# Rescheduling the weight-sum preparation in the feed-forward phase: sum blocks, scratch copies, the low-part flag and the first weight-set loads

A Trainium2 kernel in raw Bass, reviewed for correctness before it was run.

## The reference

~~~python
import numpy as np
import jax
import jax.numpy as jnp
def _softmax(x, axis=-1):
    return jax.nn.softmax(x, axis=axis)
def _gelu(x):
    return jax.nn.gelu(x, approximate=True)
def _silu(x):
    return jax.nn.silu(x)
def _sigmoid(x):
    return jax.nn.sigmoid(x)
def _layernorm(x, axis=-1, eps=1e-05):
    m = jnp.mean(x, axis=axis, keepdims=True)
    v = jnp.var(x, axis=axis, keepdims=True)
    return (x - m) / jnp.sqrt(v + eps)
def _scatter_add(tgt, idx, src, axis=0):
    return tgt.at[idx].add(src)
def _segment_sum(src, seg, n):
    return jax.ops.segment_sum(src, seg, n)
kernel_name = 'mk_decoder_preln_d1_seqx_r4_41ae4d'
def setup_inputs(seed: int=0):
    np.random.seed(seed)
    _w = jnp.asarray
    def _rec_inputs():
        import jax
        import jax.numpy as jnp
        _rk = jax.random.key(seed)
        x = -0.0003929 + 0.9999 * jax.random.normal(jax.random.fold_in(_rk, 1), (8, 512, 256), jnp.float32)
        _lenS = 512 - jax.random.randint(jax.random.fold_in(_rk, 7), (8,), 0, max(1, 512 // 4) + 1, jnp.int32)
        _lenS2 = 64 - jax.random.randint(jax.random.fold_in(_rk, 8), (8,), 0, max(1, 64 // 4) + 1, jnp.int32)
        _ctx_1024P = jax.random.normal(jax.random.fold_in(_rk, 11), (8, 16, 256), jnp.float32)
        _ctx_1024c = jax.random.dirichlet(jax.random.fold_in(_rk, 511), 0.3 * jnp.ones((16,), jnp.float32), (8, 64))
        _ctx_1024t = jnp.einsum('bsk,bkd->bsd', _ctx_1024c, _ctx_1024P)
        _ctx_1024t = _ctx_1024t * jax.lax.rsqrt(jnp.mean(jnp.square(_ctx_1024t)) + 1e-12) * 0.953939
        ctx_1024 = 2.81802e-05 + 1.00001 * (_ctx_1024t + 0.3 * jax.random.normal(jax.random.fold_in(_rk, 611), (8, 64, 256), jnp.float32))
        _validS = jnp.arange(512)[None, :] < _lenS[:, None]
        _validS2 = jnp.arange(64)[None, :] < _lenS2[:, None]
        _causal = jnp.tril(jnp.ones((512, 512), dtype=bool))
        mask_SxS2_ik1 = jnp.where(jnp.broadcast_to(_validS2[0:1, :], (512, 64)), 1, 0).astype(jnp.int32)
        return (x, ctx_1024, mask_SxS2_ik1)
    x, ctx_1024, mask_SxS2_ik1 = _rec_inputs()
    def _L0_attn_setup():
        import jax, jax.numpy as jnp
        import numpy as np
        import math
        B, T, C = (4, 512, 256)
        H, DQK, DV = (16, 64, 64)
        key = jax.random.key(seed)
        k1, k2, k3, k4, k5 = jax.random.split(key, 5)
        x_q = jax.random.normal(k1, (B, T, C), dtype=jnp.float32)
        w_q = jax.random.normal(k2, (H, DQK, C), dtype=jnp.float32) / math.sqrt(C)
        w_k = jax.random.normal(k3, (H, DQK, C), dtype=jnp.float32) / math.sqrt(C)
        w_v = jax.random.normal(k4, (H, DV, C), dtype=jnp.float32) / math.sqrt(C)
        w_o = jax.random.normal(k5, (DV * H, C), dtype=jnp.float32) / math.sqrt(C)
        return {'x_q': x_q, 'w_q': w_q, 'w_k': w_k, 'w_v': w_v, 'w_o': w_o}
    _L0_attn_all = _L0_attn_setup()
    _L0_attn_in = {k: v for k, v in _L0_attn_all.items() if k in ('w_q', 'w_k', 'w_v', 'w_o')}
    del _L0_attn_all
    def _L0_xattn_setup():
        import jax, jax.numpy as jnp
        import numpy as np
        B, N, M, D_MODEL, D_K, D_V = (8, 512, 512, 256, 256, 256)
        NEG = -1000000000.0
        key = jax.random.key(seed)
        ks = jax.random.split(key, 10)
        s = 1.0 / np.sqrt(D_MODEL)
        return {'querys': jax.random.normal(ks[0], (B, N, D_MODEL), jnp.float32), 'keys': jax.random.normal(ks[1], (B, M, D_MODEL), jnp.float32), 'values': jax.random.normal(ks[2], (B, M, D_MODEL), jnp.float32), 'mask': jax.random.randint(ks[3], (N, M), 0, 2, jnp.int32), 'Wq': jax.random.normal(ks[4], (D_K, D_MODEL), jnp.float32) * s, 'bq': jnp.zeros((D_K,), jnp.float32), 'Wk': jax.random.normal(ks[5], (D_K, D_MODEL), jnp.float32) * s, 'bk': jnp.zeros((D_K,), jnp.float32), 'Wv': jax.random.normal(ks[6], (D_V, D_MODEL), jnp.float32) * s, 'bv': jnp.zeros((D_V,), jnp.float32)}
    _L0_xattn_all = _L0_xattn_setup()
    _L0_xattn_in = {k: v for k, v in _L0_xattn_all.items() if k in ('Wq', 'bq', 'Wk', 'bk', 'Wv', 'bv')}
    del _L0_xattn_all
    def _L0_ffn_setup():
        import jax, jax.numpy as jnp
        import numpy as np
        D_IN, D_HID = (256, 1024)
        def _ternary(key, shape):
            return jax.random.randint(key, shape, -1, 2).astype(jnp.float32)
        def _tlin(x, w, s):
            return jnp.einsum('bsi,oi->bso', x, w) * s
        key = jax.random.key(seed)
        ks = jax.random.split(key, 12)
        inv = lambda fan: 1.0 / np.sqrt(fan).astype(np.float32)
        return {'x': jax.random.normal(ks[0], (4, 512, D_IN), dtype=jnp.float32), 'w1_w': _ternary(ks[1], (D_HID, D_IN)), 'w1_s': jax.random.uniform(ks[2], (D_HID,), dtype=jnp.float32) * inv(D_IN), 'w2_w': _ternary(ks[3], (D_HID, D_IN)), 'w2_s': jax.random.uniform(ks[4], (D_HID,), dtype=jnp.float32) * inv(D_IN), 'h1_w': _ternary(ks[5], (D_HID, D_HID)), 'h1_s': jax.random.uniform(ks[6], (D_HID,), dtype=jnp.float32) * inv(D_HID), 'h2_w': _ternary(ks[7], (D_HID, D_HID)), 'h2_s': jax.random.uniform(ks[8], (D_HID,), dtype=jnp.float32) * inv(D_HID), 'w3_w': _ternary(ks[9], (D_IN, D_HID)), 'w3_s': jax.random.uniform(ks[10], (D_IN,), dtype=jnp.float32) * inv(D_HID)}
    _L0_ffn_all = _L0_ffn_setup()
    _L0_ffn_in = {k: v for k, v in _L0_ffn_all.items() if k in ('w1_w', 'w1_s', 'w2_w', 'w2_s', 'h1_w', 'h1_s', 'h2_w', 'h2_s', 'w3_w', 'w3_s')}
    del _L0_ffn_all
    return {'x': x, 'ctx_1024': ctx_1024, 'mask_SxS2_ik1': mask_SxS2_ik1, 'L0_attn_w_q': _L0_attn_in['w_q'], 'L0_attn_w_k': _L0_attn_in['w_k'], 'L0_attn_w_v': _L0_attn_in['w_v'], 'L0_attn_w_o': _L0_attn_in['w_o'], 'L0_xattn_Wq': _L0_xattn_in['Wq'], 'L0_xattn_bq': _L0_xattn_in['bq'], 'L0_xattn_Wk': _L0_xattn_in['Wk'], 'L0_xattn_bk': _L0_xattn_in['bk'], 'L0_xattn_Wv': _L0_xattn_in['Wv'], 'L0_xattn_bv': _L0_xattn_in['bv'], 'L0_ffn_w1_w': _L0_ffn_in['w1_w'], 'L0_ffn_w1_s': _L0_ffn_in['w1_s'], 'L0_ffn_w2_w': _L0_ffn_in['w2_w'], 'L0_ffn_w2_s': _L0_ffn_in['w2_s'], 'L0_ffn_h1_w': _L0_ffn_in['h1_w'], 'L0_ffn_h1_s': _L0_ffn_in['h1_s'], 'L0_ffn_h2_w': _L0_ffn_in['h2_w'], 'L0_ffn_h2_s': _L0_ffn_in['h2_s'], 'L0_ffn_w3_w': _L0_ffn_in['w3_w'], 'L0_ffn_w3_s': _L0_ffn_in['w3_s']}
def reference(x, ctx_1024, mask_SxS2_ik1, L0_attn_w_q, L0_attn_w_k, L0_attn_w_v, L0_attn_w_o, L0_xattn_Wq, L0_xattn_bq, L0_xattn_Wk, L0_xattn_bk, L0_xattn_Wv, L0_xattn_bv, L0_ffn_w1_w, L0_ffn_w1_s, L0_ffn_w2_w, L0_ffn_w2_s, L0_ffn_h1_w, L0_ffn_h1_s, L0_ffn_h2_w, L0_ffn_h2_s, L0_ffn_w3_w, L0_ffn_w3_s):
    import jax
    import jax.numpy as jnp
    def _L0_attn_ref(x_q, w_q, w_k, w_v, w_o):
        import jax, jax.numpy as jnp
        import numpy as np
        import math
        B, T, C = (4, 512, 256)
        H, DQK, DV = (16, 64, 64)
        q = jnp.einsum('ntc,hdc->nhtd', x_q, w_q)
        k = jnp.einsum('ntc,hdc->nhtd', x_q, w_k)
        v = jnp.einsum('ntc,hdc->nhtd', x_q, w_v)
        a = jnp.einsum('nhtd,nhsd->nhts', q, k) / math.sqrt(q.shape[3])
        t = a.shape[2]
        causal_forbidden = jnp.arange(t)[:, None] < jnp.arange(t)[None, :]
        a = jnp.where(causal_forbidden[None, None], -jnp.inf, a)
        a = jax.nn.softmax(a, axis=3)
        y = jnp.einsum('nhts,nhsd->nthd', a, v).reshape(a.shape[0], t, -1)
        return y @ w_o
    def _L0_xattn_ref(querys, keys, values, mask, Wq, bq, Wk, bk, Wv, bv):
        import jax, jax.numpy as jnp
        import numpy as np
        B, N, M, D_MODEL, D_K, D_V = (8, 512, 512, 256, 256, 256)
        NEG = -1000000000.0
        q = querys @ Wq.T + bq
        k = keys @ Wk.T + bk
        v = values @ Wv.T + bv
        scores = jnp.einsum('bnd,bmd->bnm', q, k)
        scores = jnp.where(mask[None, :, :] == 0, NEG, scores)
        weights = jax.nn.softmax(scores, axis=2)
        out = jnp.einsum('bnm,bmd->bnd', weights, v)
        return out
    def _L0_ffn_ref(x, w1_w, w1_s, w2_w, w2_s, h1_w, h1_s, h2_w, h2_s, w3_w, w3_s):
        import jax, jax.numpy as jnp
        import numpy as np
        D_IN, D_HID = (256, 1024)
        def _ternary(key, shape):
            return jax.random.randint(key, shape, -1, 2).astype(jnp.float32)
        def _tlin(x, w, s):
            return jnp.einsum('bsi,oi->bso', x, w) * s
        h = jax.nn.silu(_tlin(x, w1_w, w1_s)) * _tlin(x, w2_w, w2_s)
        h = jax.nn.gelu(_tlin(h, h1_w, h1_s), approximate=False)
        h = jax.nn.gelu(_tlin(h, h2_w, h2_s), approximate=False)
        return _tlin(h, w3_w, w3_s)
    x = x + _L0_attn_ref(_layernorm(x, axis=-1), L0_attn_w_q, L0_attn_w_k, L0_attn_w_v, L0_attn_w_o)
    x = x + _L0_xattn_ref(_layernorm(x, axis=-1), ctx_1024, ctx_1024, mask_SxS2_ik1, L0_xattn_Wq, L0_xattn_bq, L0_xattn_Wk, L0_xattn_bk, L0_xattn_Wv, L0_xattn_bv)
    x = x + _L0_ffn_ref(_layernorm(x, axis=-1), L0_ffn_w1_w, L0_ffn_w1_s, L0_ffn_w2_w, L0_ffn_w2_s, L0_ffn_h1_w, L0_ffn_h1_s, L0_ffn_h2_w, L0_ffn_h2_s, L0_ffn_w3_w, L0_ffn_w3_s)
    return x
_drawn_inputs = setup_inputs
def setup_inputs(seed=0):
    import zlib
    import numpy as np
    out = dict(_drawn_inputs(seed))
    spreads = {'L0_xattn_bq': (0.0, 0.1), 'L0_xattn_bk': (0.0, 0.1), 'L0_xattn_bv': (0.0, 0.1)}
    factors = {}
    for name, (base, spread) in spreads.items():
        noise = np.random.default_rng([zlib.crc32(name.encode()), seed]).standard_normal(out[name].shape)
        drawn = base * np.exp(spread * noise) if base else spread * noise
        out[name] = jnp.asarray(drawn.astype(out[name].dtype))
    for name, factor in factors.items():
        out[name] = (out[name] * factor).astype(out[name].dtype)
    return out
~~~

## The kernel before

This version passed the check below.

Parts that the change does not touch are left out, as marked.

~~~python
import concourse.bass as bass
from concourse import mybir
from contextlib import ExitStack
B, T, C, H = 8, 512, 256, 16
NT = 4
NEG = -1e30
EPS = 1e-5
NG, NP = B * H, B * H // 2
FIRST_BYTE = 16512
class Waits:
    def __init__(self, e):
        self.e, self.at = e, {}
    def wait_ge(self, sem, n):
        if n > self.at.get(sem.name, 0):
            self.at[sem.name] = n
            self.e.wait_ge(sem, n)
HEAD = {
    "PE": """
        idle.0 rows.0.0 rows.0.1 idle.1 v.0 k.0 q.0 k.1 v.1 v.2 S.0.3 S.0.2 S.0.1 q.1 v.3 S.1.3 S.1.2 k.2 T.0.2
        v.4 T.0.1 T.0.0 S.1.1 q.2 k.3 AV.0.0 AV.0.1 S.2.3 T.1.2 S.2.2 q.3 T.1.1 S.2.1 T.1.0 k.4 q.4 v.5 S.3.3
        S.3.2 AV.1.0 AV.1.1 T.2.0 T.2.2 v.6 v.7 T.2.1 S.3.1 AV.2.0 S.4.3 AV.2.1 O.1 T.3.2 S.4.2 T.3.0 S.4.1
        T.3.1 k.5 q.5 AV.3.0 AV.3.1 O.2 S.5.3 S.5.2 T.4.2 T.4.0 k.6 rows.1.0 T.4.1 S.5.1 AV.4.0 rows.1.1 q.6
# ... lines 23 to 53 left out
BATCH = {
# ... lines 55 to 100 left out
TAIL = {
    "PE": """
# ... lines 103 to 109 left out
        S.63.3 S.63.2 xv.0 xv.1 xf.0 xf.1 T.62.1 S.63.1 T.62.0 xc xs.0 AV.62.0 O.61 AV.62.1 T.63.0 T.63.2 xpt.0
        T.63.1 O.62 xo.0.0 xo.0.1 AV.63.0 AV.63.1 xv.2 xv.3 xt.0.1.0 xt.0.1.1 ft.2 O.63 O.64 g.0.0 u.0.0 g.0.1
        u.0.1 g.0.2 u.0.2 g.0.3 u.0.3 g.0.4 u.0.4 g.0.5 u.0.5 g.0.6 u.0.6 g.0.7 u.0.7 ft.3""",
    "ACT": """
        yo.52.0 e.53.1.0 e.53.0.1 yo.52.1 e.53.0.0 vh.56 ph.53.2.0 ph.53.2.1 e.54.3.0 kh.55 e.54.2.0 vh.57
# ... lines 115 to 134 left out
    "DVE": """
# ... lines 136 to 143 left out
        pl.57.2.1 pl.57.2.0 m.58.3.0 m.58.2.1 m.58.2.0 m.58.0.0 m.58.0.1 m.58.3.1 pl.57.0.1 m.58.1.0 pl.57.0.0
        m.58.1.1 pl.57.1.1 vl.61 pl.57.1.0 r.58.2 ys.57.0 kl.59 ql.59 r.58.0 ys.57.1 os.56 pl.58.2.1 pl.58.2.0
        m.59.3.0 m.59.3.1 m.59.2.1 m.59.1.0 m.59.0.1 m.59.0.0 m.59.2.0 pl.58.0.0 pl.58.0.1 vl.62 m.59.1.1 bqa
        vl.63 kl.60 pl.58.1.1 pl.58.1.0 r.59.2 r.59.0 mask ys.58.0 ql.60 ys.58.1 os.57 pl.59.2.1 pl.59.2.0
        m.60.3.0 m.60.3.1 pl.59.0.0 m.60.2.0 pl.59.0.1 m.60.1.0 m.60.2.1 m.60.1.1 m.60.0.0 m.60.0.1 kl.61 r.60.2
        pl.59.1.1 ql.61 pl.59.1.0 r.60.0 os.58 ys.59.0 m.61.3.0 m.61.2.0 m.61.2.1 m.61.1.1 m.61.1.0 m.61.3.1
        m.61.0.1 m.61.0.0 pl.60.2.1 pl.60.2.0 ys.59.1 kl.62 pl.60.0.1 pl.60.0.0 pl.60.1.0 pl.60.1.1 r.61.2
        xtl.0.0.0 ql.62 ys.60.0 r.61.0 ys.60.1 xtl.0.0.1 os.59 pl.61.2.1 pl.61.2.0 m.62.3.0 m.62.2.1 m.62.3.1
        m.62.2.0 fl.0 pl.61.0.0 m.62.0.0 os.60 fl.1 pl.61.1.1 m.62.1.0 pl.61.0.1 kl.63 r.62.2 m.62.1.1 fl.2
        ql.63 m.62.0.1 ys.61.0 fl.3 xka.0 pl.61.1.0 bql xkl.0 r.62.0 xka.1 fl.4 ys.61.1 xkl.1 pl.62.2.0 m.63.2.0
        m.63.2.1 m.63.3.1 pl.62.2.1 xva.0 xva.1 m.63.3.0 xfl.0 fl.5 r.63.2 xfl.1 m.63.1.0 pl.62.1.0 m.63.1.1
        pl.62.0.0 pl.62.1.1 m.63.0.0 pl.62.0.1 m.63.0.1 fl.6 xvl.0 r.63.0 xs1.0 xs2.0 xs3.0 xs4.0 os.61 ys.62.0
        xvl.1 xr.0 ys.62.1 pl.63.0.0 pl.63.2.1 xpl.0 pl.63.0.1 pl.63.1.0 pl.63.1.1 xoa.0.0 os.62 fl.7 pl.63.2.0
        xoa.0.1 lsum.0.1 ys.63.0 fl.8 xva.2 ys.63.1 lnorm.0.1 xva.3 flag.2 fl.9 xtl.0.1.0 xtl.0.1.1 fl.10 fm.2
        fl.11 xvl.2 xvl.3 os.63 os.64 hm.0.0 hm.0.1 hl.0.0 hm.0.2 hl.0.1 hm.0.3 hl.0.2 hl.0.3 hm.0.4 fl.12
        hl.0.4 hm.0.5 lsum.1.0 flag.3 hl.0.5 fm.3 hm.0.6 hm.0.7 lnorm.1.0 hl.0.6 hl.0.7 fl.13 fl.14 fl.15 fl.16""",
    "POOL": """
        yl.51 n.53.3.1 n.53.2.0 n.53.3.0 n.53.2.1 lpow.0.0 yh.52 n.53.1.1 n.53.1.0 n.53.0.1 yl.52 n.53.0.0
        n.54.3.0 n.54.2.1 n.54.3.1 n.54.2.0 n.54.0.0 n.54.1.1 n.54.0.1 n.54.1.0 yh.53 yl.53 n.55.3.1 n.55.2.1
        n.55.3.0 n.55.0.1 n.55.1.0 n.55.1.1 n.55.0.0 yh.54 yl.54 n.55.2.0 n.56.2.1 n.56.3.1 n.56.3.0 n.56.2.0
        n.56.1.1 n.56.0.0 n.56.0.1 n.56.1.0 yh.55 yl.55 n.57.2.1 n.57.2.0 n.57.3.0 n.57.3.1 n.57.1.0 n.57.0.0
        n.57.0.1 yh.56 yl.56 n.57.1.1 n.58.3.0 n.58.2.0 n.58.3.1 n.58.2.1 n.58.0.0 n.58.1.0 yh.57 yl.57 n.58.0.1
        n.58.1.1 n.59.3.0 n.59.2.0 n.59.2.1 n.59.0.1 n.59.3.1 n.59.1.0 n.59.0.0 yh.58 yl.58 n.59.1.1 n.60.2.1
        n.60.3.0 n.60.2.0 n.60.3.1 n.60.0.0 n.60.1.1 n.60.0.1 n.60.1.0 yh.59 yl.59 n.61.3.1 n.61.2.0 n.61.2.1
        n.61.3.0 n.61.0.0 n.61.0.1 n.61.1.1 n.61.1.0 yh.60 yl.60 n.62.2.1 n.62.3.0 n.62.2.0 n.62.3.1 n.62.0.1
        n.62.1.0 n.62.0.0 n.62.1.1 yh.61 yl.61 n.63.2.1 pz n.63.3.1 n.63.3.0 n.63.2.0 n.63.1.1 n.63.0.1 n.63.0.0
        n.63.1.0 yh.62 yl.62 lpow.0.1 yh.63 yl.63 hh.0.0 hh.0.2 hh.0.4 lpow.1.0""",
    "SP": """
        xload.0 st.6 mb ld.0 ld.1 ld.2 ld.3 ld.6 ld.5 ld.4 ld.7 ld.8 ld.9 ld.10 ld.11 ld.13 ld.14 st.7 ld.12
        ld.15 xload.1 ld.16""",
}
def steps(text):
    return [(k, *map(int, a)) for k, *a in (t.split(".") for t in text.split())]
def batch(engine, c):
    out = []
    for t in BATCH[engine].split():
        kind, lag, *a = t.split(":")
        if kind in ("ls", "lc", "rs", "ln0", "ln2", "tt2", "rows", "rows_high", "rows_low"):
            n, end = c + int(lag), B
        else:
            n, end = 8 * c + 6 + int(lag), NP + (kind in ("O", "os"))
        if n < end:
            out.append((kind, n, *map(int, a)))
    return out
BY_BLOCK = 2
SUM_H = {3: "sumld", 5: "sums", 6: "sumst", 7: "sumlook"}
def later():
    ln = ("lsum", "lpow", "lnorm")
    def xs(b):
        return [(f"xs{k}", b) for k in range(1, 5)] + [("xe", b), ("xr", b)]
    def xt(b, which):
        return [(k, b, which, j) for k in ("xt", "xth", "xtl")[b >= BY_BLOCK:] for j in range(2)]
    def norm(b, which):
        return [(k, b, which) for k in ln] + [("tv" if which else "tt", b)] * (b >= BY_BLOCK)
    def xpt(b):
        return [("xpt", b), ("xph", b), ("xpl", b)]
    def xo(b):
        return [(k, b, tt) for k in ("xo", "xoa") for tt in range(2)] + [("xst", b)] + norm(b, 1)
    def also(b, at):
        n = b + 1
        out = []
        if n < B:
            first = 1 if b == 0 else 0
            if at == (("h", 0) if b == 0 else ("w", 7)):
                out += xt(n, 0)
            if at == ("h", first):
                out += [("xs", n), ("xsc", n), ("xd", n), ("xsr", n)]
            if at == ("h", 0):
                out.append(("xload2", n))
            if at == ("h", first + 1):
                out += xs(n)
            if at == ("h", first + 2):
                out += xpt(n)
            if at == ("h", first + 3):
                out += xo(n)
            if at == ("h", 6):
                out += xt(n, 1)
        if at == ("h", 7) and b + 2 < B:
            out += norm(b + 2, 0) + [("td", b + 2)]
            if b + 3 < B:
                out.append(("xload", b + 3))
        return out
    o = [("s3",), ("xload", 2)]
    o.insert(0, ("xst", 0))
    look = 0
    for b in range(B):
        if b == B - 1:
            o.append(("flag", 1))
        if b:
            for m in range(8):
                o += [(k, b, m) for k in ("g", "u", "silu", "hm")]
                if b == B - 1 and m == 2:
                    o += [("ft", 1), ("fm", 1)]
                if m:
                    o += [("hh", b, m - 1), ("hl", b, m - 1)]
                if b == B - 1 and m in (3, 5):
                    o.append(("w3", m // 2 - 1))
                if (b, m) == (1, 0):
                    o.append(("sumcp",))
                if b < 7 and m in (2, 5):
                    o.append(("sumld" if m == 2 else "sums", b))
                if b == B - 1 and m == 5:
                    o += [("src", 0, "11"), ("wld", 0)]
            o += [("hh", b, 7), ("hl", b, 7)] + also(b, ("w", 7))
        if b == B - 1:
            loads = [("src", 0, "21"), ("wld", 1), ("src", 0, "12"), ("src", 0, "22")] + [("wld", i) for i in range(2, 6)]
        for m in range(8):
            if (b, m) == (0, 0):
                o += [("h", 0, 0)] + also(0, ("h", 0)) + [("gelu", 0, 0), ("hst", 0, 0), ("big", 15)]
            elif (b, m) == (0, 1):
                o += [("h", 0, 1)] + also(0, ("h", 1)) + [("gelu", 0, 1), ("hst", 0, 1), ("big", 16)]
            elif (b, m) == (0, 3):
                o += [("h", 0, 3), ("ft", 0), ("fm", 0), ("gelu", 0, 3), ("hst", 0, 3)] + also(0, ("h", 3))
            else:
                o += [(k, b, m) for k in ("h", "gelu", "hst")] + also(b, ("h", m))
            if b == 0 and m == 2:
                o.append(("flag", 0))
            if 0 < b < 6 and m < 2:
                o.append(("look", 2 * b - 2 + m))
            if (0 < b < 6 and m == 0) or (b < 5 and m == 2):
                o.append(("lookld", look))
                look += 1
            if 1 <= b < 7 and m in (0, 5):
                o.append(("sumst" if m == 0 else "sumlook", b))
            if b in (0, 6) and m in SUM_H:
                o.append((SUM_H[m], b and 7))
            if b == B - 1:
                o.append(loads[m])
                if 1 < m < 6:
                    o += [(k, 0, 0, m - 2) for k in ("oh", "ol")]
                if m == 6:
                    o += [("tsum", 0, j, k) for j in range(3) for k in range(4)]
    o.append(("use", 1))
    o.append(("wld", 6))
    for p in range(B // 2):
        o += pair(p)
    return o
PRODUCTS = 7
QUARTER = {1: 0, 4: 1, 5: 2, 6: 3}
def pair(p):
    o = []
    last = p == B // 2 - 1
    def after(i, m):
        if i == 0:
            return [("s1", p, m)]
        if i == 1:
            return [("c11", p, m)]
        return [(("u2", "u3", "c21", "c22", "c12")[i - 2], p, m)]
    def split(q, m):
        return [("ge", p, q, m)] * (q > 0) + [("Gh", p, q, m), ("Gl", p, q, m)]
    for i in range(PRODUCTS):
        new = (p, i + 1) if i < PRODUCTS - 1 else (p + 1, 0)
        for m in range(4):
            o.append(("prod", p, i, m))
            if new[0] < B // 2:
                o += [("oh", *new, m), ("ol", *new, m)]
            if m:
                o += after(i, m - 1)
            if m > 1 and i in QUARTER:
                o += split(QUARTER[i], m - 2)
        o += after(i, 3)
        if i in QUARTER:
            o += split(QUARTER[i], 2) + split(QUARTER[i], 3)
        if i == 0:
            if p:
                o += [("go", p - 1, 3), ("of", 2 * p - 1), ("xg", 2 * p + 1)]
            o += [("tsum", p, 3, k) for k in range(4)]
        if i == 2:
            o.append(("go", p, 0))
            if p == 0:
                o += [("xg", 0), ("xg", 1)]
        if 2 <= i <= 5 and not last:
            o.append(("src", p + 1, ("11", "12", "22", "21")[i - 2]))
        if i == 5:
            if not last:
                o += [("tsum", p + 1, j, k) for j in range(3) for k in range(4)]
            o += [("go", p, 1), ("of", 2 * p)]
            if not last:
                o.append(("xg", 2 * p + 2))
    o.append(("go", p, 2))
    if last:
        o += [("go", p, 3), ("of", 2 * p + 1)]
    return o
LOOP = range(6)
ORDER = {engine: steps(HEAD[engine]) + [i for c in LOOP for i in batch(engine, c)] + steps(TAIL[engine])
# ... lines 329 to 331 left out
def counted(engine, *kinds):
    seq = [i for i in ORDER[engine] if i[0] in kinds]
    return {i[1:] if len(kinds) == 1 else i: n + 1 for n, i in enumerate(seq)}
def program(nc, A, out):
    RMAX = bass.bass_isa.ReduceOp.max
    f32, f32r, i32 = mybir.dt.float32, mybir.dt.float32r, mybir.dt.int32
    ACT, ALU, AX = mybir.ActivationFunctionType, mybir.AluOpType, mybir.AxisListType
    root = ExitStack()
    x1_d = nc.dram_tensor("x1_scratch", (B, T, C), f32, kind="Internal").ap()
    x2_d = nc.dram_tensor("x2_scratch", (B, T, C), f32, kind="Internal").ap()
    xt_d = nc.dram_tensor("xt_scratch", (B, 4, 128, 256), f32, kind="Internal").ap()
    xa_d = nc.dram_tensor("xa_scratch", (B, 4, 128, 256), f32, kind="Internal").ap()
    ws_d = nc.dram_tensor("ws_scratch", (7, 128, 2048), f32, kind="Internal").ap()
    h_d = nc.dram_tensor("h_scratch", (B, 8, 128, T), f32, kind="Internal").ap()
# ... lines 346 to 349 left out
    def sem(name):
        return root.enter_context(nc.semaphore(name))
    def at(kb, name, shape, dt=f32):
        return nc.alloc_sbuf_tensor_at(name, shape, dt, offset=FIRST_BYTE + round(1024 * kb))
    psum = [root.enter_context(nc.psum_tensor(f"bank{i}", [128, 512], f32)) for i in range(8)]
# ... lines 355 to 364 left out
    L = 1.65625
    Wq = at(L, "Wq", [128, 2, 2, 1024], f32r)
    Wk = at(L + 16, "Wk", [128, 2, 2, 1024], f32r)
    Wv = at(L + 32, "Wv", [128, 2, 2, 1024], f32r)
    Vb = [at(L + k, f"V{i}", [128, NT, 4, 256], f32r) for i, k in enumerate((48, 148))]
    XTb = [at(L + 64 + 8 * i, f"XT{i}", [128, 2, 2, 512], f32r) for i in range(2)]
    xn = at(L + 80, "xn", [128, NT, 256])
    xb = [at(L + k, f"x{i}", [128, NT, 256]) for i, k in enumerate((88, 202, 84))]
    Kb = [at(L + k, f"K{i}", [128, 2, 512], f32r) for i, k in enumerate((92, 100))]
    Qb = [at(L + k, f"Q{i}", [128, 2, 512], f32r) for i, k in enumerate((96, 104))]
    Pb = [at(L + 108 + 10 * i, f"P{i}", [128, 2, 1280]) for i in range(2)]
    PT = at(L + 128, "PT", [128, 2, 2, 1280], f32r)
# ... lines 377 to 398 left out
    qf = [at(L + 88 + 2 * i, f"qf{i}", [128, 512]) for i in range(2)]
    xs = [at(L + k, f"xs{i}", [128, NT, 256]) for i, k in enumerate((84, 118))]
    xns = at(L + 80, "xns0", [128, NT, 256])
    vT = at(L + 100, "vT", [128, 4, 2, 256], f32r)
# ... lines 403 to 410 left out
    go = at(L + 122, "go", [128, 1024])
    hw = [at(L + k, f"hw{m}", [128, 2, 1024], f32r) for m, k in enumerate((148, 156, 128, 136, 164, 172, 180, 188))]
    Hb = [at(L + k, f"Hb{m}", [128, 2, 512], f32r) for m, k in enumerate((32, 36, 40, 48, 52, 56, 60, 144))]
    gt = [at(L + k, f"gt{i}", [128, 512]) for i, k in enumerate((46, 126, 196))]
    kbias = at(L + 200, "kbias", [128, 512])
    stC = at(L + 202, "stageC", [128, 1024])
    opb = [at(L + k, f"op{i}", [128, 4, 2, 512], f32r) for i, k in enumerate((0, 172))]
    srcb = [at(L + k, f"src{i}", [128, 4, 512]) for i, k in enumerate((64, 16, 24, 72, 80))]
    wset = [at(L + k, f"ws{i}", [128, 4, 4, 128], f32r) for i, k in enumerate((108, 198, 148, 156, 128, 136, 164))]
    sA = at(L + 188, "sA", [128, 4, 512])
    uB = at(L + 48, "uB", [128, 4, 512])
    G = [at(L + k, f"G{i}", [128, 2, 512], f32r) for i, k in enumerate((32, 36, 40, 44, 56, 60, 144, 122))]
    Gf = [at(L + k + 2, f"Gf{i}", [128, 512]) for i, k in enumerate((32, 36, 40, 44, 56, 60, 144, 122))]
    xg = [at(L + k, f"xg{i}", [128, NT, 256]) for i, k in enumerate((118, 88))]
    fout = [at(L + k, f"ft{i}", [128, 512]) for i, k in enumerate((126, 196))]
    s_const = sem("s_const")
    s_cld = [sem(f"s_cld{k}") for k in range(5)]
# ... lines 428 to 443 left out
    flat = lambda w, i: w[:, i, :, :].rearrange("p k f -> p (k f)")
    own = (slice(0, 64), slice(64, 128))
    OFF = {0: 0, 1: 512, 3: 896, 2: 1024}
    POFF = {3: 0, 2: 512, 1: 896, 0: 1152}
    S_COLS = {3: (0, 512), 2: (0, 384), 1: (0, 256), 0: (256, 384)}
# ... lines 449 to 453 left out
    for name, W, scale, c, a, b, k in (
# ... lines 455 to 460 left out
        t = stage[k].rearrange("p (k f) -> p k f", k=2) if c is None else stage[k][:, 0:b - a]
        apieces.append((src, part(W, 0, c, a, b), part(W, 1, c, a, b), scale, t, k))
    for c in range(2):
        cs = slice(c * 1024, c * 1024 + 1024)
        apieces.append((A["wo"][:, cs], flat(Wo, 0)[:, cs], flat(Wo, 1)[:, cs], 1.0, stage[5 + c], 5 + c))
    again = {7: 3, 8: 5, 9: 6}
    K_W, Q_W, V_W, O_W = (1, 5), (2, 7), (3, 8), 10
    STAGED = {(0, 0): 2, (0, 1): 3, (1, 0): 8, (1, 1): 5}
    banks, earlier = {}, {}
    user, turn = [None] * 8, 0
    for item in ORDER["PE"]:
        if item[0] == "prod":
            use = (item[3],)
        elif item[0] == "go" and item[2] in (0, 2):
            use = (4, 5) if item[2] == 0 else (6, 7)
        elif item[0] in ("S", "T"):
            use, turn = (turn % 8, (turn + 1) % 8), turn + 2
        elif item[0] in ("rows", "k", "q", "v", "AV", "O", "xk", "xf", "xc", "xv", "xs", "xsr", "xpt", "xt", "xo", "ft", "g", "u", "h"):
            use, turn = (turn % 8,), turn + 1
        else:
            continue
        banks[item] = [psum[k] for k in use]
        earlier[item] = [user[k] for k in use if user[k] is not None]
        for j, k in enumerate(use):
            user[k] = (item, j)
    bank = {item: b[0] for item, b in banks.items()}
    def read_done(item, j):
# ... lines 488 to 509 left out
        if kind == "xv":
            return s_xvf, n + 1
        if kind == "xs" and n:
            return s_xsc, n
        if kind in ("xs", "xsr"):
# ... lines 515 to 523 left out
        if kind == "u":
            return s_h, 8 * n + a[1] + 1
        if kind == "ft":
            return s_flag, FLAGS.index(n) + 1
        if kind == "h":
# ... lines 529 to 564 left out
    def pe_attention(e, w):
# ... lines 566 to 583 left out
        def project(P, kind):
            b, fs = P // 8, slice(P % 8 * 128, P % 8 * 128 + 128)
            W, X = (Wk if kind == "k" else Wq), XTb[b % 2]
            out, = claim(w, (kind, P))
# ... lines 588 to 592 left out
        def values(n):
            Hf, t = divmod(n, 4)
            b, hh = divmod(Hf, 2)
            X = XTb[b % 2]
            out, = claim(w, ("v", n))
            ts, fs = slice(t * 128, t * 128 + 128), slice(hh * 512, hh * 512 + 512)
            w.wait_ge(s_alo, V_W[hh])
            w.wait_ge(s_xlo, xT_done(b))
# ... lines 601 to 603 left out
        def scores(P, i0):
            Q, K = Qb[P % 2], Kb[P % 2]
            out = claim(w, ("S", P, i0))
            w.wait_ge(s_qklo, 2 * P + 2)
            for i in ((1, 0) if i0 == 1 else (i0,)):
                qs, at = slice(i * 128, i * 128 + 128), slice(*S_COLS[i])
                for k, (x, y) in enumerate(((0, 0), (0, 1), (1, 0))):
                    for a in range(2):
                        m = e.matmul(out[a][:, at], Q[own[a], x, qs], K[own[a], y, 0:128 * (i + 1)], start=k == 0,
# ... lines 613 to 625 left out
        def weighted(P, a):
            V = Vb[P // 4 % 2]
# ... lines 628 to 639 left out
        def out_product(L):
# ... lines 641 to 644 left out
            for t in (2 * tt, 2 * tt + 1):
                o, ts = out[:, t % 2 * 256:t % 2 * 256 + 256], slice(t * 128, t * 128 + 128)
                for i in range(2):
                    P = 2 * Qr + i
                    Y = Yb[P % 4]
# ... lines 650 to 690 left out
    def dve_attention(e, w):
# ... lines 692 to 759 left out
        def row_max(P, i, a):
# ... lines 761 to 765 left out
            else:
                w.wait_ge(s_const, 5)
                w.wait_ge(s_alo, STAGED[P, a])
            e.tensor_tensor_reduce(P_tile(P, i, a), banks["S", P, max(i, 1)][a][:, slice(*S_COLS[i])], cmask[:, 512 - n:512], -1.0, 3.0e38,
                                   ALU.add, ALU.min, stats[P % 4][:, k:k + 1]).then_inc(s_max, 1)
        def recip(P, i0):
# ... lines 772 to 783 left out
    def pool_attention(e, w):
# ... lines 785 to 798 left out
        def y_low(P):
            Y = Yb[P % 4]
# ... lines 801 to 849 left out
    LN = [i[1:] for i in ORDER["DVE"] if i[0] == "lsum"]
    XT = [i[1:3] for i in ORDER["DVE"] if i[0] == "xtl" and i[3] == 0]
# ... lines 852 to 871 left out
    s_sld, s_sst, s_ssum, s_slook = sem("s_sld"), sem("s_sst"), sem("s_ssum"), sem("s_slook")
    s_sand, s_wcp = sem("s_sand"), sem("s_wcp")
    s_src, s_T2 = [sem(f"s_src{k}") for k in range(5)], sem("s_T2")
    s_ws = [sem(f"s_ws{k}") for k in range(3)]
# ... lines 876 to 887 left out
    ct = A["ctxT"].rearrange("p k n -> p (k n)")
    for src, dst, cs, k in ((ct, ctr, 0, 0), (ct, ctr, 1, 1), (A["xwk"], XWk, 0, 0), (A["xwq"], XWq, 0, 1),
                            (A["xwv"], XWv, 0, 0)):
        c = slice(cs * 512, cs * 512 + 512)
        pieces.append((src[:, c], fl4(dst, 0)[:, c], fl4(dst, 1)[:, c], halves[k], k))
    for W, n, tiles in ((w1, "w1", "BA"), (w2, "w2", "BA")):
        for k in range(2):
            cs = slice(k * 1024, k * 1024 + 1024)
            pieces.append((A[n][:, cs], W[:, 0, k, :], W[:, 1, k, :], *wholes[tiles[k]]))
    for m in range(8):
        pieces.append((A["h1"][m], hw[m][:, 0, :], hw[m][:, 1, :], *wholes["FBACFBAC"[m]]))
    ld_at = [16 * len([q for q in pieces[:j + 1] if q[4] == p[4]]) for j, p in enumerate(pieces)]
    tile_after = {2: (0,), 3: (1,), 4: (2,), 7: (5,), 8: (6,), 10: (7,), 11: (8,), 13: (9,), 14: (10,), 15: (11,), 16: (12,)}
# ... lines 901 to 917 left out
    SET = (0, 1, 2, 4, 6, 5, 3)
    add_at, ge_at = counted("DVE", "u2", "u3", "c21", "c22", "c12"), counted("ACT", "c11", "ge")
    def roles(p):
# ... lines 921 to 923 left out
        return r
    def loads(p, role):
        at = roles(p)[role]
        n = sum(roles(q)[x] == at for q in range(p + 1) for x in ("11", "12", "22", "21"))
# ... lines 928 to 957 left out
    POOL_HI = (0, 2, 4)
    FLAGS = (2, 3, 0, 1)
    LOOKED = {2: 4, 3: 8, 0: 12}
# ... lines 961 to 963 left out
    def pe_rest(e, w, steps):
# ... lines 965 to 993 left out
        for item in ORDER["PE"]:
# ... lines 995 to 1108 left out
            elif kind == "h":
# ... lines 1110 to 1114 left out
                hidden(out, lambda i, c: Hb[c][:, i, :], m, lambda c: (s_hlo, 8 * b + c + 1),
                       {(0, 0): 3, (0, 4): 0}.get((b, m)), b + 1 if m == (2 if b == 0 else 1) and b + 1 < B else 0).then_inc(s_hid, 1)
            elif kind == "prod":
                p, i, m = a
# ... lines 1119 to 1123 left out
                with e.If_ne(low, 0):
                    for k in range(4):
                        for part in range(2):
                            n = e.matmul(out[:, :], W[:, m, k, :].bitcast(f32), x[:, k, part, :].bitcast(f32),
                                         start=fresh and k == part == 0, stop=k == 3 and part == 1, skip_group_check=True)
                    n.then_inc(s_pr, 1)
                with e.Else():
                    for k in range(4):
                        for part in range(2):
                            n = e.matmul(out[:, :], W[:, m, k, :], x[:, k, part, :], start=fresh and k == part == 0,
                                         stop=k == 3 and part == 1, skip_group_check=True)
                    n.then_inc(s_pr, 1)
            elif kind == "go":
# ... lines 1137 to 1140 left out
                w.wait_ge(s_w3lo, 2)
                rows = [slice(t * 128, t * 128 + 128) for t in range(NT)]
                k0, first = 4 * (q in (1, 2)), q in (0, 2)
                for j in range(2):
                    at = [out[j][:, 256 * t:256 * t + 256] for t in range(2)]
                    for c in range(4):
                        g = G[slot(p, q, c)]
                        for part in range(2):
                            w.wait_ge((s_Ghi, s_Glo)[part], 4 * (4 * p + q) + c + 1)
                            for t in range(2):
                                n = e.matmul(at[t], g[:, part, rows[2 * j + t]], w3[0][:, k0 + c, :],
                                             start=first and c == part == t == 0, stop=c == 3 and part == 1,
                                             skip_group_check=True)
                            if c == 3 and part == 0:
                                with e.If_ne(low, 0):
                                    for k in range(4):
# ... lines 1157 to 1163 left out
    def act_rest(e, w, steps):
        def copy(dst, src):
            return e.activation(dst, src, ACT.Copy)
        for item in ORDER["ACT"]:
# ... lines 1168 to 1249 left out
            elif kind == "silu":
# ... lines 1251 to 1263 left out
                e.activation(gt[n % 3][:, :], bank["g", b, m][:, :], ACT.Silu,
                             scale=s1c[:, 0, m:m + 1]).then_inc(s_silu, 1)
            elif kind == "hh" and a[1] not in POOL_HI:
                b, m = a
                n = 8 * b + m
# ... lines 1269 to 1326 left out
    def dve_rest(e, w, steps):
        def minus(dst, x, y):
            return e.tensor_tensor(dst, x, y.bitcast(f32), ALU.subtract)
        for item in ORDER["DVE"]:
# ... lines 1331 to 1370 left out
            elif kind == "lnorm":
# ... lines 1372 to 1374 left out
                w.wait_ge(s_x2T, min(2 * LN.index((b, which)), 4 * BY_BLOCK))
                if which and b >= BY_BLOCK:
                    w.wait_ge(s_xtt, 4 * (b - BY_BLOCK + 1))
                elif b > BY_BLOCK:
# ... lines 1379 to 1398 left out
            elif kind == "tv":
# ... lines 1400 to 1402 left out
                for r in range(4):
                    for q in range(4):
                        rs, qs = slice(32 * r, 32 * r + 32), slice(32 * q, 32 * q + 32)
                        x = xns[rs, :, :].rearrange("p t (k q j) -> p q k t j", k=2, q=4)[:, q]
                        y = xtd[qs, :].rearrange("p (k t r i) -> p r k t i", k=2, t=NT, r=4)[:, r]
# ... lines 1408 to 1497 left out
            elif kind == "hl":
# ... lines 1499 to 1501 left out
                minus(Hb[m][:, 1, :], g[:, :], Hb[m][:, 0, :]).then_inc(s_hlo, 1)
            elif kind == "flag":
                i = a[0]
                if i == 1:
# ... lines 1506 to 1511 left out
                e.tensor_reduce(flags[:, 2 * i:2 * i + 1], r, AX.X, ALU.max).then_inc(s_found, 1)
            elif kind == "fm":
                w.wait_ge(s_ft, FLAGS.index(a[0]) + 1)
                e.tensor_reduce(flags[0:1, 2 * a[0] + 1:2 * a[0] + 2], bank["ft", a[0]][0:1, 0:128], AX.X, ALU.max).then_inc(s_flag, 1)
            elif kind == "look":
                k = a[0]
# ... lines 1518 to 1522 left out
            elif kind == "w3":
                cs = slice(a[0] * 1024, a[0] * 1024 + 1024)
                w.wait_ge(s_w3hi, a[0] + 1)
                minus(w3f[1][:, cs], stage3[a[0]], w3f[0][:, cs]).then_inc(s_w3lo, 1)
            elif kind == "sumlook":
                j = a[0]
                bits = stC[:, :].bitcast(i32)
# ... lines 1530 to 1581 left out
    def pool_rest(e, w, steps):
        for item in ORDER["POOL"]:
# ... lines 1584 to 1590 left out
            elif kind == "lpow":
                w.wait_ge(s_ln2, ln_at(*a) + 3)
                e.tensor_tensor(sm[:, :, 8:9], sm[:, :, 8:9], half[:, :].rearrange("p (t o) -> p t o", o=1),
                                ALU.pow).then_inc(s_rstd2, 1)
            elif kind == "hh" and a[1] in POOL_HI:
                b, m = a
                n = 8 * b + m
# ... lines 1598 to 1606 left out
                e.tensor_scalar(Hb[m][:, 0, :], gt[n % 3][:, :], 1.0, 1.0, ALU.mult, ALU.mult).then_inc(s_hhi[0], 1)
            elif kind == "sums":
                j = a[0]
                x = [stC[:, 256 * q:256 * q + 256] for q in range(4)]
# ... lines 1611 to 1617 left out
            elif kind == "tsum":
# ... lines 1619 to 1622 left out
                if j == 0:
                    w.wait_ge(*loads(p, "22"))
                    w.wait_ge(*loads(p, "12"))
                    if p:
                        w.wait_ge(s_olo, 28 * p)
# ... lines 1628 to 1630 left out
                else:
                    if j == 1:
                        w.wait_ge(*loads(p, "11"))
                    else:
                        w.wait_ge(s_olo, 28 * p + 4 * (j - 2) + k + 1)
                    w.wait_ge(s_T2, 16 * p + 4 * (j - 1) + k + 1)
                e.tensor_tensor(out, x, y, ALU.subtract).then_inc(s_T2, 1)
    def sp_rest(e, w):
        for item in ORDER["SP"]:
# ... lines 1640 to 1666 left out
            elif kind == "s3":
                w.wait_ge(s_T, T_P0)
                e.dma_start(s3b[:, :], A["s3"].broadcast_to([128, 256])).then_inc(s_cld[4], 16)
            elif kind == "xload2" and a[0]:
                b = a[0]
                w.wait_ge(s_ln2, ln_at(b - 1, 1) + 4)
# ... lines 1673 to 1676 left out
                if b > BY_BLOCK:
                    w.wait_ge(s_x2lo, xt_at(b - 1, 1))
                else:
                    for s in staged_done((14,)):
                        w.wait_ge(*s)
                w.wait_ge(s_xtt, 4 * (b - BY_BLOCK + 1))
                e.dma_start(xt_d[b].rearrange("q p f -> p q f"), xtt[:, :, :]).then_inc(s_xts, 16)
                w.wait_ge(s_xts, 16 * (b - BY_BLOCK + 1))
                for q in range(4):
                    e.dma_start(xtd[32 * q:32 * q + 32, :].rearrange("p (a f) -> p a f", a=4),
                                xt_d[b, q].rearrange("(a p) f -> p a f", a=4)).then_inc(s_xtd, 16)
            elif kind == "xst":
                w.wait_ge(s_xacc2, 2 * a[0] + 2)
                e.dma_start(x2_v[a[0]], xs[0][:, :, :]).then_inc(s_x2st, 16)
            elif kind == "hst":
                b, m = a
                n = 8 * b + m
                w.wait_ge(s_gelu, n + 1)
                e.dma_start(h_d[b, m], go_[n % 2]).then_inc(s_hst[n % 2], 16)
            elif kind == "lookld":
                k = a[0]
                if k == 0:
                    for s in staged_done((15,)):
                        w.wait_ge(*s)
                w.wait_ge(s_rest, k)
                e.dma_start(stA[:, :], looks[k]).then_inc(s_look, 16)
            elif kind == "w3":
                k = a[0]
                if k == 0:
                    w.wait_ge(s_rest, len(looks))
                else:
                    w.wait_ge(s_ln2, ln_at(B - 1, 1) + 4)
                    w.wait_ge(s_x2st, 16 * B)
                e.dma_start(stage3[k], A["w3"][:, k * 1024:k * 1024 + 1024]).then_inc(s_wl3[k], 16)
            elif kind == "sumld":
                j = a[0]
                m, cs = j // 2, slice(256 * (j % 2), 256 * (j % 2) + 256)
                if j == 0:
                    for s in staged_done((15,)):
                        w.wait_ge(*s)
                w.wait_ge(s_slook, j)
                for i in range(2):
                    e.dma_start(stC[:, 512 * i:512 * i + 512].rearrange("p (h f) -> p h f", h=2),
                                A["h2"][m + 4 * i].rearrange("p (h f) -> p h f", h=2)[:, :, cs]).then_inc(s_sld, 16)
            elif kind == "sumcp":
                for q, (m0, cs) in enumerate(((0, slice(0, 512)), (0, slice(512, 1024)), (4, slice(512, 1024)))):
                    e.dma_start(ws_d[(0, 1, 6)[q]].rearrange("p (m f) -> p m f", m=4),
                                A["h2"][m0:m0 + 4, :, cs].rearrange("m p f -> p m f")).then_inc(s_wcp, 16)
            elif kind == "sumst":
                j = a[0]
                m = j // 2
                cs = slice(512 * m + 256 * (j % 2), 512 * m + 256 * (j % 2) + 256)
                w.wait_ge(s_ssum, 4 * j + 4)
                e.dma_start(ws_d[2:6, :, cs].rearrange("s p f -> p s f"),
                            stC[:, :].rearrange("p (s f) -> p s f", s=4)).then_inc(s_sst, 16)
            elif kind == "wld":
                i = a[0]
                w.wait_ge(s_sst, 16 * 8)
                w.wait_ge(s_wcp, 48)
                if i < 2:
                    w.wait_ge(s_xo, 2 * B)
                    w.wait_ge(s_slook, 8)
                else:
                    w.wait_ge(s_hid, 8 * (B - 1) + i - 1)
                    if i > 2:
                        w.wait_ge(s_ws[i % 3], 16 * (i // 3))
                e.dma_start(wset[i][:, :, :, :].bitcast(f32).rearrange("p m k n -> p (m k n)"), ws_d[SET[i]]).then_inc(s_ws[i % 3], 16)
            elif kind == "src":
                p, r = a
                if p == 0:
                    if r != "11":
                        w.wait_ge(s_gu, 16 * B)
                    if r == "11":
                        w.wait_ge(s_w3lo, 2)
                else:
                    i = {"11": 2, "12": 3, "22": 4, "21": 5}[r]
                    w.wait_ge(s_olo, 28 * (p - 1) + 4 * i + 4)
                    w.wait_ge(s_T2, 16 * p)
                b, m0 = 2 * p + (r[1] == "2"), 4 * (r[0] == "2")
                w.wait_ge(s_hst[0], 64 * (b + 1))
                w.wait_ge(s_hst[1], 64 * (b + 1))
                sem_, _ = loads(p, r)
                e.dma_start(srcb[roles(p)[r]][:, :, :], h_d[b, m0:m0 + 4].rearrange("k p t -> p k t")).then_inc(sem_, 16)
            elif kind == "xg":
                b = a[0]
                if b == 0:
                    w.wait_ge(s_ln2, ln_at(B - 1, 0) + 4)
                elif b == 1:
                    w.wait_ge(s_xts, 16 * (B - BY_BLOCK))
                    w.wait_ge(s_xklo, 2)
                else:
                    for j in range(2):
                        w.wait_ge(s_final[2 * (b % 2) + j], 16 * (b // 2))
# ... lines 1770 to 1805 left out
def kernel(**inputs):
# ... lines 1807 to 1810 left out
    I = {k: np.asarray(v) for k, v in inputs.items()}
# ... lines 1812 to 1818 left out
    a = {
# ... lines 1820 to 1833 left out
        "h1": mkt(I["L0_ffn_h1_w"]),
        "h2": mkt(I["L0_ffn_h2_w"]),
        "w3": kt(I["L0_ffn_w3_w"]),
        "sc": np.stack([col(I[f"L0_ffn_{n}_s"]) for n in ("w1", "w2", "h1", "h2")], 1),
        "s3": I["L0_ffn_w3_s"].reshape(1, 256),
    }
    a = {k: np.ascontiguousarray(v) for k, v in a.items()}
    nc = _bacc.Bacc("TRN2", target_bir_lowering=False, num_devices=1)
    aps = {k: nc.dram_tensor(f"in_{k}", v.shape, _mybir.dt.from_np(v.dtype), kind="ExternalInput").ap()
           for k, v in a.items()}
    out = nc.dram_tensor("out_0", (B, T, C), _mybir.dt.float32, kind="ExternalOutput").ap()
# ... lines 1845 to 1848 left out
~~~

## The change

The kernel prepares sums of quarters of `h2` for its seven-product block multiplication, storing them in the DRAM scratch `ws_d` and loading them back as weight sets. The change gives each batch from 1 to 7 exactly one sum block, so that batch 6 no longer carries two. It spreads the three `sumcp` DRAM copies over batches 1 to 3. The flag that depends on the last sum block, and the load that reuses that block's staging tile, move later into batch 7 to match.

~~~diff
--- before.py
+++ after.py
@@ -185,9 +185,9 @@
         if n < end:
             out.append((kind, n, *map(int, a)))
     return out
 BY_BLOCK = 2
-SUM_H = {3: "sumld", 5: "sums", 6: "sumst", 7: "sumlook"}
+FIRST_SUM = {3: "sumld", 5: "sums", 6: "sumst", 7: "sumlook"}
 def later():
     ln = ("lsum", "lpow", "lnorm")
     def xs(b):
         return [(f"xs{k}", b) for k in range(1, 5)] + [("xe", b), ("xr", b)]
@@ -226,28 +226,24 @@
     o = [("s3",), ("xload", 2)]
     o.insert(0, ("xst", 0))
     look = 0
     for b in range(B):
-        if b == B - 1:
-            o.append(("flag", 1))
         if b:
             for m in range(8):
                 o += [(k, b, m) for k in ("g", "u", "silu", "hm")]
-                if b == B - 1 and m == 2:
-                    o += [("ft", 1), ("fm", 1)]
                 if m:
                     o += [("hh", b, m - 1), ("hl", b, m - 1)]
                 if b == B - 1 and m in (3, 5):
                     o.append(("w3", m // 2 - 1))
-                if (b, m) == (1, 0):
-                    o.append(("sumcp",))
-                if b < 7 and m in (2, 5):
+                if b < 4 and m == 0:
+                    o.append(("sumcp", b - 1))
+                if m in (2, 5):
                     o.append(("sumld" if m == 2 else "sums", b))
                 if b == B - 1 and m == 5:
                     o += [("src", 0, "11"), ("wld", 0)]
             o += [("hh", b, 7), ("hl", b, 7)] + also(b, ("w", 7))
         if b == B - 1:
-            loads = [("src", 0, "21"), ("wld", 1), ("src", 0, "12"), ("src", 0, "22")] + [("wld", i) for i in range(2, 6)]
+            loads = [("src", 0, "21"), ("src", 0, "12"), ("wld", 1), ("src", 0, "22")] + [("wld", i) for i in range(2, 6)]
         for m in range(8):
             if (b, m) == (0, 0):
                 o += [("h", 0, 0)] + also(0, ("h", 0)) + [("gelu", 0, 0), ("hst", 0, 0), ("big", 15)]
             elif (b, m) == (0, 1):
@@ -262,12 +258,14 @@
                 o.append(("look", 2 * b - 2 + m))
             if (0 < b < 6 and m == 0) or (b < 5 and m == 2):
                 o.append(("lookld", look))
                 look += 1
-            if 1 <= b < 7 and m in (0, 5):
-                o.append(("sumst" if m == 0 else "sumlook", b))
-            if b in (0, 6) and m in SUM_H:
-                o.append((SUM_H[m], b and 7))
+            if b and m in (0, 5 if b < B - 1 else 1):
+                o.append(("sumlook" if m else "sumst", b))
+            if b == 0 and m in FIRST_SUM:
+                o.append((FIRST_SUM[m], 0))
+            if b == B - 1:
+                o += [("flag", 1)] * (m == 1) + [("ft", 1), ("fm", 1)] * (m == 3)
             if b == B - 1:
                 o.append(loads[m])
                 if 1 < m < 6:
                     o += [(k, 0, 0, m - 2) for k in ("oh", "ol")]
@@ -1718,11 +1716,12 @@
                 for i in range(2):
                     e.dma_start(stC[:, 512 * i:512 * i + 512].rearrange("p (h f) -> p h f", h=2),
                                 A["h2"][m + 4 * i].rearrange("p (h f) -> p h f", h=2)[:, :, cs]).then_inc(s_sld, 16)
             elif kind == "sumcp":
-                for q, (m0, cs) in enumerate(((0, slice(0, 512)), (0, slice(512, 1024)), (4, slice(512, 1024)))):
-                    e.dma_start(ws_d[(0, 1, 6)[q]].rearrange("p (m f) -> p m f", m=4),
-                                A["h2"][m0:m0 + 4, :, cs].rearrange("m p f -> p m f")).then_inc(s_wcp, 16)
+                q = a[0]
+                m0, cs = ((0, slice(0, 512)), (0, slice(512, 1024)), (4, slice(512, 1024)))[q]
+                e.dma_start(ws_d[(0, 1, 6)[q]].rearrange("p (m f) -> p m f", m=4),
+                            A["h2"][m0:m0 + 4, :, cs].rearrange("m p f -> p m f")).then_inc(s_wcp, 16)
             elif kind == "sumst":
                 j = a[0]
                 m = j // 2
                 cs = slice(512 * m + 256 * (j % 2), 512 * m + 256 * (j % 2) + 256)
~~~

## The check

The check is the build for the chip, then a run in the instruction-level simulator with its race detector on. The run must end, and the outputs must be finite and agree with the reference within bounds. The ways it can end:

A. it passes
B. a data race: two accesses to the same memory (SBUF, PSUM or DRAM) that nothing orders, a PSUM bank conflict among them
C. a semaphore race: a wait that different increments can meet, or an increment or clear that is not ordered with a wait and can change what the wait sees
D. deadlock or hang: instructions wait on each other for ever, whether the build finds the cycle, the simulator stops, or the run times out
E. NaN or inf turns up in an output or on the way
F. wrong values: finite, but they differ from the reference by more than the check allows
G. a read of memory that was never written or still holds another tile's data, or an access out of bounds
H. the build refuses the kernel: no space, an operand or instruction that the hardware rules do not allow, or a check of the builder such as low-precision accumulation
I. the chip stops the program with an error

## The review, before the run

The change only moves items in `later()` and splits `sumcp`. The risk is therefore in the order each engine now sees, measured against waits that were left as they were.

**SP order in batch 7, the place of least trust.** `sumld`, `sumst`, `wld`, `src` and `hst` are all handled in `sp_rest`, which walks `ORDER["SP"]` in sequence. A wait that fails holds everything behind it.

- In the g/u loop of b = 7, m = 2 emits `sumld 7`. At m = 5 it emits `sums 7` for Pool, then the unchanged `[("src", 0, "11"), ("wld", 0)]`.
- The h loop follows. At m = 0 it emits `hst 7.0`, then `sumst 7`, then `src 0 21`. At m = 1 it emits `sumlook 7` and `flag 1`.
- SP therefore meets `wld 0` before `sumst 7`.

The `wld` handler is untouched and begins with `w.wait_ge(s_sst, 16 * 8)`. The only increment shown for `s_sst` is the 16 from each `sumst`:

- `sumst 0` is in b = 0 at h m = 6, and `sumst 1` to `sumst 6` are in b = 1 to 6 at h m = 0. That makes 7 × 16 = 112 by the time SP reaches `wld 0`.
- The missing 16 come from `sumst 7`, which stands later in the same queue, so 128 cannot be reached.
- `Waits.wait_ge` drops a wait only if SP has already waited for at least that count, and 128 has not been met before.

The old schedule emitted `sumst 7` at b = 6, h m = 6, ahead of `wld 0`, so the same wait was satisfiable.

A second wait has the same problem. For i < 2 the handler also waits `s_slook, 8`, the count that the eighth `sumlook` completes, and `sumlook 7` is now at h m = 1. `wld 1` was moved to slot m = 2, after that point; `wld 0` was not moved. Set 0 is `ws_d[0]`, filled by `sumcp 0`, so its data does not need `sumst 7`, but the code waits for it.

With SP stopped, no later `hst`, `src`, `wld` or output store is issued. The products wait for weights and sources that never arrive. The run cannot end.

**Checked and found safe:**

- `sumcp`: three items for b = 1, 2, 3 with q = 0, 1, 2 give 3 × 16 = 48, matching `w.wait_ge(s_wcp, 48)`. Only the full count is waited for, and the destinations `ws_d[0]`, `[1]` and `[6]` are disjoint from `ws_d[2:6]`.
- `sumld 7` waits `s_slook, 7`, supplied by `sumlook 6` at b = 6, h m = 5. This is earlier and does not depend on SP's later work.
- Sum blocks: each j from 0 to 7 appears once in each of `sumld`, `sums`, `sumst` and `sumlook`, in increasing order.
- `stC` at L+202 overlaps `wset[1]` at L+198 to L+206. `wld 1` waits `s_slook, 8` before overwriting it.
- `flag 1` comes after `sumlook 7` on DVE. `ft 1` and `fm 1` remain last, which fits `FLAGS = (2, 3, 0, 1)`.
- The moved `ft 1` takes its PSUM bank from the PE-order walk, so `bank` and `earlier` recompute with it.
- `src 0 12` ahead of `wld 1` needs only `s_gu` and the two `s_hst` counts of earlier batches.
- Shapes, dtypes and arithmetic are unchanged.

The lines that distribute `later()` over the engines are not shown. Only a reordering there could rescue this, and nothing suggests one.

Chances: A 4%, B 3%, C 1%, D 89%, E 0.5%, F 1%, G 0.5%, H 1%, I 0%.

Forecast: D

## The result

The version deadlocked.

~~~text
DeadlockException: Deadlock detected!
simulate(): machine quiescent with 40 timeline(s) still parked — deadlock:
  core 0 I-1882: parked on SemWait { wait: SyncWait { sync_type: semaphore, id: 228, ant_name: Some("s_src2"), wait_mode: sem_ge_imm, wait_value: Some(16), wait_reg: None }, receive_overhead_ns: 8 }
  core 0 I-22421: parked on DeviceAcquire { device: Engine { engine: PE, component: WAIT_STAGE }, role: OTHER, parts: DeviceParts { mask: 65535, mode: 0 } }
  core 0 I-22421: parked on SemWait { wait: SyncWait { sync_type: semaphore, id: 215, ant_name: Some("s_found"), wait_mode: sem_ge_imm, wait_value: Some(4), wait_reg: None }, receive_overhead_ns: 29 }
  core 0 I-22423: parked on DeviceAcquire { device: Engine { engine: PE, component: WAIT_STAGE }, role: OTHER, parts: DeviceParts { mask: 65535, mode: 0 } }
  core 0 I-22424: parked on DeviceAcquire { device: Engine { engine: PE, component: WAIT_STAGE }, role: OTHER, parts: DeviceParts { mask: 65535, mode: 0 } }
  core 0 I-22425: parked on DeviceAcquire { device: Engine { engine: PE, component: WAIT_STAGE }, role: OTHER, parts: DeviceParts { mask: 65535, mode: 0 } }
  core 0 I-22426: parked on DeviceAcquire { device: Engine { engine: PE, component: WAIT_STAGE }, role: OTHER, parts: DeviceParts { mask: 65535, mode: 0 } }
  core 0 I-22427: parked on DeviceAcquire { device: Engine { engine: PE, component: WAIT_STAGE }, role: OTHER, parts: DeviceParts { mask: 65535, mode: 0 } }
  core 0 I-22428: parked on DeviceAcquire { device: Engine { engine: PE, component: WAIT_STAGE }, role: OTHER, parts: DeviceParts { mask: 65535, mode: 0 } }
  core 0 I-22429: parked on DeviceAcquire { device: Engine { engine: PE, component: WAIT_STAGE }, role: OTHER, parts: DeviceParts { mask: 65535, mode: 0 } }
  core 0 I-22437: parked on DeviceAcquire { device: Engine { engine: PE, component: WAIT_STAGE }, role: OTHER, parts: DeviceParts { 
~~~

## The repair

A later version passed the same check. Against the failing version:

~~~diff
--- before.py
+++ after.py
@@ -1724,25 +1724,26 @@
             elif kind == "sumst":
                 j = a[0]
                 m = j // 2
                 cs = slice(512 * m + 256 * (j % 2), 512 * m + 256 * (j % 2) + 256)
                 w.wait_ge(s_ssum, 4 * j + 4)
                 e.dma_start(ws_d[2:6, :, cs].rearrange("s p f -> p s f"),
                             stC[:, :].rearrange("p (s f) -> p s f", s=4)).then_inc(s_sst, 16)
             elif kind == "wld":
                 i = a[0]
-                w.wait_ge(s_sst, 16 * 8)
                 w.wait_ge(s_wcp, 48)
+                if i:
+                    w.wait_ge(s_slook, 8)
                 if i < 2:
                     w.wait_ge(s_xo, 2 * B)
-                    w.wait_ge(s_slook, 8)
                 else:
                     w.wait_ge(s_hid, 8 * (B - 1) + i - 1)
+                    w.wait_ge(s_sst, 16 * 8)
                     if i > 2:
                         w.wait_ge(s_ws[i % 3], 16 * (i // 3))
                 e.dma_start(wset[i][:, :, :, :].bitcast(f32).rearrange("p m k n -> p (m k n)"), ws_d[SET[i]]).then_inc(s_ws[i % 3], 16)
             elif kind == "src":
                 p, r = a
                 if p == 0:
                     if r != "11":
                         w.wait_ge(s_gu, 16 * B)
                     if r == "11":
~~~

## Why

**The fault.** The change moves the last sum block, j = 7, into batch 7. It leaves a load that waits for that block at its old place, ahead of the block's store.

For b = 7 the g/u loop of `later()` still emits `o += [("src", 0, "11"), ("wld", 0)]` at m = 5. The new line `o.append(("sumlook" if m else "sumst", b))` emits `sumst 7` in the h loop, at m = 0, and `sumlook 7` at m = 1. `sp_rest` handles `wld` and `sumst` from the single list `ORDER["SP"]`. On SP, `wld 0` therefore comes first and `sumst 7` later.

**The arithmetic.** The `wld` handler begins with `w.wait_ge(s_sst, 16 * 8)`, which is 128. The shown increment of `s_sst` is 16 per `sumst`. Blocks 0 to 6 come before `wld 0` and give 7 × 16 = 112. The missing 16 belong to `sumst 7`, behind the wait on the same engine.

In the earlier version `sumst 7` stood in the h loop of batch 6, so 128 was reachable.

The next doubtful wait, `w.wait_ge(s_slook, 8)`, also applied to `wld 0` and needs `sumlook 7`. The handler of `sumlook` is partly left out. For j > 0 the handler of `sumld` reloads `stC` after waiting only for `s_slook`, so `sumlook` likely covers the store's read of `stC` itself. That makes this wait depend on `sumst 7` too; it is inferred.

**The message.**
- One instruction is parked on `s_src2` at 16, the count of a first load into source tile 2. `src 0 21`, `src 0 12` and `src 0 22` all follow `wld 0` on SP. `src 0 11` precedes it.
- A PE instruction is parked on `s_found` at 4. `FLAGS = (2, 3, 0, 1)` puts flag 1 fourth, and its increment is on DVE, after `sumlook 7`. With `sumst 7` never issued, `flag 1` does not finish and `ft 1` on PE holds the queue behind it. The wait inside `ft` is left out, so this link is also inferred.

**The repair.**
- Moving `w.wait_ge(s_sst, 16 * 8)` into the `else` branch frees `wld 0` and `wld 1`. The first load to meet it is `wld 2`, in the h loop at m = 4, after `sumst 7` at m = 0.
- Putting `s_slook` under `if i:` frees `wld 0` from `sumlook 7`. By the inference above, the first edit alone would leave the cycle closed (not run).

This is a cure, because the dropped waits protected nothing for those loads. `SET` starts with 0, 1, so `wld 0` and `wld 1` read `ws_d[0]` and `ws_d[1]`. `sumcp` fills both, and `w.wait_ge(s_wcp, 48)` remains. `sumst` writes only `ws_d[2:6]`.

`wset[0]` occupies L+108 to L+116, away from `stC` at L+202 to L+206. `wset[1]` occupies L+198 to L+206 and does overlap `stC`, so `wld 1` keeps the `s_slook` wait. It stands at h m = 2, after `sumlook 7`.

For i ≥ 2 the `s_slook` wait is new in the text. `Waits` drops it, because SP has already waited for 8 at `wld 1`. The split of `sumcp` has no part in the fault: it still gives 48.

**Not settled.** The printed message is cut off and shows no line that names SP or `s_sst`. Which engine holds I-1882 and which source uses tile 2 are not shown.

## On a chip

Yes: the semaphore increment is queued behind the wait that needs it, so the chip would stop there as well. The Trainium skill's "Debugging Trainium Hangs" lists an unsatisfiable set of semaphore waits as a cause of hangs, seen as an execute timeout; no chip run is shown.

## The review in hindsight

The review named the fault and chose D. The deciding step was to lay the items out in SP order and count: "SP therefore meets `wld 0` before `sumst 7`", then 7 × 16 = 112 against a wait for 128. It also checked that `Waits` could not drop the wait.

It saw that `w.wait_ge(s_slook, 8)` was a second obstacle for `wld 0`, which matches the repair's second edit. It noted that set 0 is filled by `sumcp 0`, that `ws_d[0]` and `ws_d[1]` are disjoint from `ws_d[2:6]`, and that `wset[1]` overlaps `stC`. The repair rests on these facts, and on one that the review did not state: `wset[0]` lies clear of `stC`.

It predicted that sources would never arrive, which fits the park on `s_src2`. It did not follow the stall through `sumlook 7` and `flag 1` to PE's wait on `s_found`, though it had `sumlook 7`, `flag 1` and `ft 1` in view; the wait inside `ft` is in the code left out, and this does not affect the forecast.

## What to carry to other kernels

When a producer is moved later in a static per-engine order, list every wait that needs its increment and check that neither the producer nor anything it depends on is queued behind such a wait on the same in-order engine. Count the increments issued before the waiter and compare them with the waited value. A wait for the total over all blocks binds a load even when the load reads none of the late ones, so check which waits each load's own source and destination need. Before dropping or lowering a wait, check what later items on that engine rely on it, and remember that a partial count on a semaphore shared by several DMAs in flight does not say which of them has landed.
